# A change to a kernel

A Trainium2 kernel in raw Bass. Each change is traced through the code before it is run; then its result is given, and at the end why.

## The inputs

From the reference program:

~~~python
kernel_name = 'mk_flamingo_gated_d1_seqx_r2_970b48'
~~~

The reference program's inputs, by name, type and shape:

~~~text
x: float32 [2, 2048, 512]
ctx_1024: float32 [2, 77, 512]
mask_BxSxS2_ik0: int32 [2, 2048, 77]
g_xattn: float32 [1]
g_ffn: float32 [1]
L0_xattn_Wq: float32 [512, 512]
L0_xattn_bq: float32 [512]
L0_xattn_Wk: float32 [512, 512]
L0_xattn_bk: float32 [512]
L0_xattn_Wv: float32 [512, 512]
L0_xattn_bv: float32 [512]
L0_xattn_Wo: float32 [512, 512]
L0_xattn_bo: float32 [512]
L0_ffn_gate_w: float32 [8, 512]
L0_ffn_w1: float32 [8, 512, 2048]
L0_ffn_w2: float32 [8, 2048, 512]
~~~

## The kernel

This version passes the check below. Parts that the changes do not touch are left out, as marked.

~~~python
from contextlib import ExitStack
import numpy as np
import concourse.bass as bass
from concourse import mybir
F32 = mybir.dt.float32
F32R = mybir.dt.float32r
BF16 = mybir.dt.bfloat16
I32 = mybir.dt.int32
U32 = mybir.dt.uint32
ALU = mybir.AluOpType
ACT = mybir.ActivationFunctionType
AX = mybir.AxisListType
P = 128
# ... lines 14 to 19 left out
STEPS = BITS // BITS_PER_STEP
# ... lines 21 to 30 left out
def flamingo_layer(nc, x, ctx_in, mask, g_xattn, g_ffn, Wq, bq, Wk, bk, Wv, bv, Wo, bo, gate_w, w1, w2, out):
    B, S, D = x.shape
# ... lines 33 to 35 left out
    KD = D // P
    KF = F // P
    TB = S // P
    NT = B * TB
    Q = 4
    NQ = NT // Q
    QB = NQ // B
    NC = CAP // P
# ... lines 44 to 47 left out
    SCALE = float(D) ** -0.5
    assert JE <= P and D == BANK and CAP == BANK and J <= P and KD == NC == 4 and KF == 16 and B == 2 and E == 8
# ... lines 50 to 52 left out
    xn_rows = [nc.dram_tensor(f"xn_rows{b}", [S, D], F32, kind="Internal").ap() for b in range(B)]
# ... lines 54 to 58 left out
    with whole:
# ... lines 60 to 93 left out
            block_i = choice("block_i", I32)
            part_i = choice("part_i", I32)
        y = keep("y", [P, NC, D], F32)
        onehot = keep("onehot", [P, TB, P], BF16)
        blockhot = keep("blockhot", [P, TB, NC], BF16)
        carried = keep("carried", [P, TB, NC, NV], BF16)
        got = keep("got", [P, NC, NV], F32)
        slot_gate = keep("slot_gate", [P, B, NC], F32)
        slot_row = keep("slot_row", [P, B, NC], U32)
        slot_source = keep("slot_source", [P, NC], U32)
        spare_gate = keep("spare_gate", [P, 1], F32)
        next_gate = keep("next_gate", [P, B, 2, NC], F32)
        next_row = keep("next_row", [P, B, NC], U32)
        no_row = keep("no_row", [P, NC], U32)
        xg = keep("xg", [P, B, NC, D], F32)
        raw1 = keep("raw1", [P, 2, KD, 2 * P], F32)
        raw2 = keep("raw2", [P, 2, D], F32)
        def overlay(name, shape, dt):
            with ExitStack() as there:
                return there.enter_context(nc.sbuf_tensor(name, shape, dt))
        xp = overlay("xp", [P, B, 2, KD, CAP], F32R)
        hid1 = overlay("hid1", [P, KF, CAP], F32)
        hid1_low = keep("hid1_low", [P, KF, CAP], F32R)
        early = ExitStack()
        def first(name, shape, dt, stack=early):
            return stack.enter_context(nc.sbuf_tensor(name, shape, dt))
        with early:
            mean_m = first("mean_m", [P, P], F32)
            bias_rows = first("bias_rows", [3 * KD, P], F32)
            bo_all = first("bo_all", [J, D], F32)
            gate_raw = first("gate_raw", [E, D], F32)
            cols = first("cols", [P, 3 * KD + KD * E], F32)
            ctx_raw = first("ctx_raw", [J, B, D], F32)
            ctxT = first("ctxT", [P, KD, B, J], F32)
            kT = first("kT", [P, KD, BJ], F32)
            vT = first("vT", [P, KD, BJ], F32)
            qkg = first("qkg", [P, KD, B, JE], F32)
            voT = first("voT", [P, KD, B, J], F32)
            projections = ExitStack()
            with projections:
                raw_k, raw_q, raw_v, raw_o, wkT, wvT, woT = (
                    first(n, [P, KD, D], F32, projections)
                    for n in ("raw_k", "raw_q", "raw_v", "raw_o", "wkT", "wvT", "woT"))
            xT = first("xT", [P, 2, KD, Q * P], F32)
            sT = first("sT", [JE, 2, Q * P], F32)
            x1 = first("x1", [P, 2, Q, D], F32)
            xn2 = first("xn2", [P, 2, Q, D], F32)
            sc = first("sc", [P, 2, Q, J], F32)
            ex = first("ex", [P, 2, Q, J], F32)
            gates_raw = first("gates_raw", [P, 2], F32)
            qkc = first("qkc", [P, KD, B, JE], F32)
            cb = first("cb", [P, B, J], F32)
            vo = first("vo", [P, B, D], F32)
            vg = first("vg", [P, B, E], F32)
            mask_i = first("mask_i", [P, NT, J], I32)
            mflag = first("mflag", [P, Q, J], F32)
            mbias = first("mbias", [P, 2, Q, J], F32)
            eT = first("eT", [P, 2, Q * P], F32)
            spare = onehot[:, :, :].rearrange("p (q t) s -> p q (t s)", q=Q)
            xsum = first("xsum", [P, 2, Q], F32)
            xmean = first("xmean", [P, 2, Q], F32)
            xvar = first("xvar", [P, 2, Q], F32)
            st2 = first("st2", [P, Q, 6], F32)
            mv2 = first("mv2", [P, 2, Q, 2], F32)
            norm1 = first("norm1", [P, 2, 2, Q], F32)
            norm2 = first("norm2", [P, 2, 4, Q], F32)
            powers = first("powers", [P, Q], F32)
            smax = first("smax", [P, 2, Q], F32)
            smaxn = first("smaxn", [P, 2, Q], F32)
            rsum = first("rsum", [P, 2, Q], F32)
            rinv = first("rinv", [P, 2, Q], F32)
            xg1 = first("xg1", [P, 2, Q, E], F32)
            lg1 = first("lg1", [P, 2, Q, E], F32)
            vrow_i = first("vrow_i", [P, NT], I32)
            vpar_i = first("vpar_i", [P, 1], I32)
            iota_i = first("iota_i", [P, P], I32)
            x_s = first("x_s", [P, 3, Q, D], F32)
        whl = keep("whl", [P, 2, 2, 14, P], F32R)
        w2hl = keep("w2hl", [P, 4, 2, D], F32R)
# ... lines 173 to 175 left out
        hid0 = overlay("hid0", [P, 4, CAP], F32)
# ... lines 177 to 192 left out
        squares_done = sem("squares_done")
# ... lines 194 to 196 left out
        normed1 = sem("normed1")
# ... lines 198 to 203 left out
        sc_ready = sem("sc_ready")
# ... lines 205 to 265 left out
        def add(name, i, by, after=None):
# ... lines 267 to 303 left out
        def prep_pe(pe):
            pe.wait_ge(consts, 1)
            for n, (name, i, _, after) in enumerate(steps):
# ... lines 307 to 319 left out
                elif name == "ctx":
# ... lines 321 to 323 left out
                elif name.startswith("turn"):
# ... lines 325 to 327 left out
                elif name in ("kT", "vT"):
# ... lines 329 to 335 left out
                elif name == "cb":
# ... lines 337 to 339 left out
                elif name == "mean":
# ... lines 341 to 344 left out
                elif name == "qk":
# ... lines 346 to 350 left out
                elif name == "vo":
# ... lines 352 to 354 left out
                elif name == "voT":
# ... lines 356 to 358 left out
                elif name == "vg":
# ... lines 360 to 364 left out
        def prep_out(eng, mine, is_act):
# ... lines 366 to 375 left out
            for n, (name, i, by, _) in enumerate(steps):
# ... lines 377 to 382 left out
                elif name == "ctx":
                    last = copy(ctxT[:, :, i, :], bk[:, 0:KD * J].rearrange("p (k j) -> p k j", k=KD))
                elif name == "turn_k":
                    last = copy(wkT[:, i, :], bk[:, :])
                elif name == "turn_v":
                    last = copy(wvT[:, i, :], bk[:, :])
                elif name == "turn_o":
                    last = copy(woT[:, i, :], bk[:, :])
                elif name in ("kT", "vT"):
                    eng.wait_ge(prep_act, 1)
                    for h in range(2):
                        c = 2 * i + h
                        at = c + (0 if name == "kT" else KD)
                        last = copy((kT if name == "kT" else vT)[:, c, :], bk[:, h * BJ:(h + 1) * BJ],
                                    bias=cols[:, at:at + 1])
                elif name == "cb":
                    last = copy(cb[:, :, :].rearrange("p b j -> p (b j)"), bk[:, 0:BJ], scale=SCALE)
                elif name == "qk":
# ... lines 401 to 407 left out
                elif name == "mean":
# ... lines 409 to 412 left out
                elif name == "vo":
                    eng.wait_ge(gates_done, 1)
                    eng.wait_ge(consts, 3)
                    eng.tensor_tensor(vo[0:J, i, :], bk[0:J, :], bo_all[:, :], ALU.add).then_inc(vo_sum, 1)
                    eng.wait_ge(vo_sum, i + 1)
                    last = eng.tensor_scalar(vo[0:J, i, :], vo[0:J, i, :], gates[0:J, 0:1], None, ALU.mult)
                elif name == "voT":
                    last = copy(voT[:, :, i, :], bk[:, 0:KD * J].rearrange("p (k j) -> p k j", k=KD))
                elif name == "vg":
                    last = copy(vg[0:J, :, :], bk[0:J, 0:B * E].rearrange("p (b e) -> p b e", b=B))
                last.then_inc(mine, 1)
        turns = []
        for it in range(NQ + 1):
            turns += [("x", it, i) for i in range(Q) if it < NQ]
            turns += [("e", it - 1, 0)] if it >= 1 else []
            turns += [("s", it, 0)] if it < NQ else []
        turn_at = {t: n for n, t in enumerate(turns)}
# ... lines 430 to 436 stand in the diff
            wait(pe, turn_out, turn_at[turn] - 2)
        def attention_pe(pe, between):
            for it in range(NQ + 1):
                q = it
                if q < NQ:
                    pe.wait_ge(x_in[q % 3], 16 * (q // 3 + 1))
                    for i in range(Q):
                        pe_bank_free(pe, ("x", q, i))
                        for k in range(KD):
# ... lines 446 to 452 stand in the diff
                    pe_bank_free(pe, ("e", q, 0))
                    for i in range(Q):
                        last = pe.transpose(turn_bank(("e", q, 0))[0:J, i * P:(i + 1) * P], ex[:, q % 2, i, :],
                                            ident[:, :])
                    last.then_inc(turned, 1)
                q = it
                if q < NQ:
                    b = q // QB
                    if q == 0:
                        wait_evacuated(pe, step_at["mean", 0])
                    pe_bank_free(pe, ("s", q, 0))
                    pe.wait_ge(turn_out, turn_at["x", q, Q - 1] + 1)
                    for k in range(KD):
# ... lines 466 to 475 stand in the diff
                        b = q // QB
                        if i == 0:
                            if q == 0:
                                wait_evacuated(pe, len(steps) - 1)
                            pe.wait_ge(turn_out, turn_at["e", q, 0] + 1)
                            wait(pe, logit_out, q)
                        n = Q * q + i
                        wait(pe, added, n - 1)
                        pe.matmul(O_BANKS[n % 2][:, :], eT[:, q % 2, i * P:(i + 1) * P], vo[:, b, :],
                                  start=True, stop=True).then_inc(weighed, 1)
                        last = pe.matmul(VG_BANK[:, i * E:(i + 1) * E], eT[:, q % 2, i * P:(i + 1) * P], vg[:, b, :],
                                         start=True, stop=True)
                        if i == Q - 1:
                            last.then_inc(routed, 1)
                    q = it
                    if i == 1 and q < NQ:
                        pe.wait_ge(turn_out, turn_at["s", q, 0] + 1)
                        wait(pe, sc_ready, q)
                        for t in range(Q):
# ... lines 495 to 503 stand in the diff
                wait(act, squares_done, q)
                for i in range(Q):
                    last = act.activation(spare[:, i, :], x_s[:, q % 3, i, :], ACT.Copy,
                                          accum_out=xsum[:, q % 2, i:i + 1])
                last.then_inc(x_summed, 1)
                act.wait_ge(x_summed, q + 1)
                act.activation(xmean[:, q % 2, :], xsum[:, q % 2, :], ACT.Copy, scale=-1.0 / D).then_inc(mean_ready, 1)
            def squares(q):
                act.wait_ge(mean_ready, q + 1)
                wait(act, normed1, q - 1)
                for i in range(Q):
                    last = act.activation(spare[:, i, :], x_s[:, q % 3, i, :], ACT.Square,
                                          bias=xmean[:, q % 2, i:i + 1], accum_out=xvar[:, q % 2, i:i + 1])
                last.then_inc(squares_done, 1)
            sums(0)
            for it in range(NQ + 1):
                q = it
                if q < NQ:
                    for i in range(Q):
                        act.wait_ge(turned, turn_at["x", q, i] + 1)
                        if q >= 2:
                            act.wait_ge(turned, turn_at["s", q - 2, 0] + 1)
                        act.activation(xT[:, q % 2, :, i * P:(i + 1) * P],
                                       turn_bank(("x", q, i))[:, :].rearrange("p (k t) -> p k t", k=KD), ACT.Copy)\
                           .then_inc(turn_out, 1)
                q = it - 1
                if q >= 0:
                    act.wait_ge(turned, turn_at["e", q, 0] + 1)
                    wait(act, routed, q - 1)
                    act.wait_ge(consts, 3)
                    act.activation(eT[0:J, q % 2, :], turn_bank(("e", q, 0))[0:J, :], ACT.Copy).then_inc(turn_out, 1)
                if it == CHOOSE_FROM:
# ... lines 536 to 541 stand in the diff
                    act.wait_ge(turned, turn_at["s", q, 0] + 1)
                    wait(act, scored, q - 1)
                    act.activation(sT[:, q % 2, :], turn_bank(("s", q, 0))[0:JE, :], ACT.Copy).then_inc(turn_out, 1)
                    if q + 1 < NQ:
                        sums(q + 1)
                    act.wait_ge(smax_ready, q + 1)
                    if q >= 2:
                        act.wait_ge(turned, turn_at["e", q - 2, 0] + 1)
                        act.wait_ge(added, Q * (q - 1))
                    for i in range(Q):
                        last = act.activation(ex[:, q % 2, i, :], sc[:, q % 2, i, :], ACT.Exp,
                                              bias=smaxn[:, q % 2, i:i + 1], accum_out=rsum[:, q % 2, i:i + 1])
                    last.then_inc(exped, 1)
        def attention_pool(pool):
            own = Tally(pool_own)
            def first_deviations(q):
                s = q % 2
                pool.wait_ge(squares_done, q + 1)
                own.mark(pool.tensor_scalar(norm1[:, s, 0, :], xvar[:, s, :], 1.0 / D, EPS, ALU.mult, ALU.add))
# ... lines 561 to 569 left out
                own.mark(pool.tensor_tensor(nm[:, s, 3, :], nm[:, s, 1, :], nm[:, s, 2, :], ALU.mult))
                pool.wait_ge(pool_own, own.n)
            def mask_biases(q):
                if q == 0:
                    pool.wait_ge(mask_in, 16)
                    wait_evacuated(pool, step_at["cb", 0])
                wait(pool, sc_ready, q - 1)
                wait(pool, mask_ready, q)
                own.mark(pool.tensor_scalar(mflag[:, :, :], mask_i[:, Q * q:Q * q + Q, :], 0.0, MASKED,
                                            ALU.is_equal, ALU.mult))
                pool.wait_ge(pool_own, own.n)
                pool.tensor_tensor(mbias[:, q % 2, :, :], mflag[:, :, :],
                                   cb[:, q // QB, :].unsqueeze(1).to_broadcast([P, Q, J]), ALU.add)\
                    .then_inc(mask_ready, 1)
            mask_biases(0)
            first_deviations(0)
            for it in range(NQ + 1):
                if it + 1 < NQ:
                    mask_biases(it + 1)
                if it == NQ:
                    w1_low_pool(pool, 0, 0, 0)
                    for c in range(NC):
                        gather_pool(pool, 0, 0, c)
                    promote_pool(pool, 0, 0)
                if it == 0:
                    first_deviations(1)
                q = it - 1
                if q >= 0:
                    pool.wait_ge(x1_stats, q + 1)
                    if q >= 2:
                        pool.wait_ge(logit_out, q - 1)
                        pool.wait_ge(xn_out[q % 2], 16 * (q // 2))
                    second_deviations(q)
                    for i in range(Q):
                        if i == Q // 2 and it + 1 < NQ:
                            first_deviations(it + 1)
                        pool.tensor_scalar(xn2[:, q % 2, i, :], x1[:, q % 2, i, :], norm2[:, q % 2, 2, i:i + 1],
                                           norm2[:, q % 2, 3, i:i + 1], ALU.mult, ALU.add).then_inc(normed2, 1)
        def attention_dve(dve, own, between):
            def step(ins):
                own.mark(ins)
                dve.wait_ge(dve_own, own.n)
            def logits_out(q):
# ... lines 613 to 618 left out
                dve.tensor_tensor(logits[:, q // QB, (q % QB) * Q:(q % QB) * Q + Q, :], lg1[:, 1, :, :],
                                  norm2[:, s, 2, :].unsqueeze(2).to_broadcast([P, Q, E]), ALU.mult)\
                   .then_inc(logit_out, 1)
            def weigh(q, i):
                n = Q * q + i
                if i == 0:
                    dve.wait_ge(exped, q + 1)
                    step(dve.reciprocal(rinv[:, q % 2, :], rsum[:, q % 2, :]))
                    if q >= 2:
                        dve.wait_ge(x1_out[q % 2], 16 * (q // 2))
                        dve.wait_ge(normed2, Q * (q - 1))
                dve.wait_ge(weighed, n + 1)
                dve.scalar_tensor_tensor(out=x1[:, q % 2, i, :], in0=O_BANKS[n % 2][:, :],
                                         scalar=rinv[:, q % 2, i:i + 1], in1=x_s[:, q % 3, i, :],
                                         op0=ALU.mult, op1=ALU.add).then_inc(added, 1)
            for it in range(NQ + 1):
                if it >= 2:
# ... lines 636 to 643 stand in the diff
                    dve.wait_ge(scored, q + 1)
                    dve.wait_ge(normed1, q + 1)
                    dve.wait_ge(mask_ready, q + 1)
                    if q >= 1:
                        dve.wait_ge(exped, q)
                    for i in range(Q):
                        last = dve.scalar_tensor_tensor(out=sc[:, q % 2, i, :], in0=bk[:, i, 0:J],
                                                        scalar=norm1[:, q % 2, 1, i:i + 1],
                                                        in1=mbias[:, q % 2, i, :], op0=ALU.mult, op1=ALU.add)
                        own.mark(last) if i < Q - 1 else last.then_inc(sc_ready, 1)
                    dve.wait_ge(sc_ready, q + 1)
                    own.mark(dve.tensor_copy(xg1[:, q % 2, :, :], bk[:, :, J:JE]))
                    dve.wait_ge(dve_own, own.n)
# ... lines 657 to 683 stand in the diff
            for i in range(2):
                eng.wait_ge(x1_out[i], 16 * (NQ // 2))
                eng.wait_ge(xn_out[i], 16 * (NQ // 2))
        NE = TB * E
        N_PIECES = STEPS + 2
        def flat(t):
            return t[:, :, :].rearrange("p t e -> p (t e)")
        def over_tiles(t):
            return t.unsqueeze(1).to_broadcast([P, TB, E])
        def tile_counts(dve, dst, flags):
            with nc.allow_low_precision(reason="counts up to 16"):
                return dve.tensor_reduce(dst, flags, AX.X, ALU.add)
        def choice_act(act, b):
            act.wait_ge(pdiff, b + 1)
            act.activation(flat(pexp), flat(prob), ACT.Exp).then_inc(pexped, 1)
        def choice_start_dve(dve, own, b):
            dve.wait_ge(logit_out, QB * (b + 1))
# ... lines 701 to 705 left out
        def choice_dve(dve, own, b, piece):
# ... lines 707 to 709 left out
            if b == 0 and piece == 0:
                choice_start_dve(dve, own, 0)
            if piece == 0:
# ... lines 713 to 718 left out
            if 1 <= piece <= STEPS:
                s = piece - 1
# ... lines 721 to 728 left out
            if piece < STEPS:
                s = piece
# ... lines 731 to 745 left out
            elif piece == STEPS:
# ... lines 747 to 757 left out
            elif piece == STEPS + 1:
# ... lines 759 to 773 left out
        def running_place(pe, flags, at):
            d, f = CHOICE_BANK[:, at:at + NE], flat(flags)
# ... lines 776 to 779 left out
        def choice_pe(pe, b, piece):
            if piece < STEPS:
                if b == 0 and piece == 0:
                    pe.wait_ge(consts, CONSTS)
                pe.wait_ge(bit_count, b * STEPS + piece + 1)
                total = CHOICE_BANK[:, 0:CANDS * E]
                if b == 0:
                    for t in range(TB):
                        last = pe.matmul(total.rearrange("p (c e) -> p c e", c=CANDS), ones_m[:, :],
                                         atleast[:, :, t, :],
                                         start=(t == 0), stop=(t == TB - 1))
                else:
                    last = pe.matmul(total, ones_m[:, :], count[:, :, :].rearrange("p c e -> p (c e)"),
                                     start=True, stop=True)
                last.then_inc(bit_total, 1)
            elif piece == STEPS:
                pe.wait_ge(pick_in, 3 * b + 1)
                running_place(pe, above, NE)
                pe.wait_ge(pick_in, 3 * b + 2)
                running_place(pe, tied, 0)
                pe.wait_ge(pick_in, 3 * b + 3)
                pe.matmul(CHOICE_BANK[:, 2 * NE:2 * NE + E], ones_m[:, :], count[:, 0, :], start=True, stop=True)\
                  .then_inc(pick_sum, 1)
# ... lines 803 to 815 stand in the diff
        BANK_A, BANK_B, BANK_D, BANK_G = bank[4], bank[5], bank[6], bank[7]
        A11, A12, A22, S1, S2, S3, S4 = range(7)
        B11, B21, B22, T1, T2, T3, T4 = range(7)
        NP = KF // 2
        COMBINED = 5
        U2_IS, U3_IS, C22_IS, C21_IS, C12_IS = range(1, COMBINED + 1)
        P1_IS, P6_IS, P5_IS, P7_IS, P2_IS, P4_IS, P3_IS = range(1, 8)
        V, U2, U3 = (mix[:, i * CAP:(i + 1) * CAP] for i in range(3))
        SUMS, B12_COPY = mix[:, 0:2 * CAP], mix[:, 2 * CAP:2 * CAP + 2 * P]
        SLOTS_AT = {1: 0, 3: 1}
        GATHER_AT = {2: 0, 4: 1}
        TOKENS_AT = {1: 0, 4: 1, 7: 2, 10: 3}
        PROMOTE_AT = 12
        RUN_ON = 2
        def is_plain(e):
            return isinstance(e, int) and e == 0
        def pair_no(e, b, p):
# ... lines 833 to 872 left out
        def wait_w1_slot_free(eng, e, b, p):
# ... lines 874 to 876 left out
            elif isinstance(e, int) and e == 1 and p < 2:
# ... lines 878 to 907 left out
        def w1_low_pool(pool, e, b, p):
            high, low = whl[:, p % 2, HIGH, :, :].bitcast(F32), whl[:, p % 2, LOW, :, :]
            pool.wait_ge(w1_high, pair_no(e, b, p) + 1)
            if is_plain(e):
                for half in range(2):
                    last = pool.tensor_tensor(low[:, 4 * half:4 * half + 4, :].rearrange("p i f -> p (i f)"),
                                              raw1[:, p % 2, 2 * half:2 * half + 2, :].rearrange("p k f -> p (k f)"),
                                              high[:, 4 * half:4 * half + 4, :].rearrange("p i f -> p (i f)"),
                                              ALU.subtract)
                last.then_inc(w1_low, 1)
            else:
                pool.tensor_tensor(low[:, 2 * A11:2 * A11 + 4, :], raw1[:, p % 2, :, 0:P],
                                   high[:, 2 * A11:2 * A11 + 4, :], ALU.subtract)
                pool.tensor_tensor(low[:, 2 * A22:2 * A22 + 2, :], raw1[:, p % 2, 2:4, P:2 * P],
                                   high[:, 2 * A22:2 * A22 + 2, :], ALU.subtract)
                pool.wait_ge(w1_sum_high, pairs_before(e, p) + 1)
                pool.tensor_tensor(low[:, 2 * S1:2 * S1 + 4, :], wsum[:, 0:4, :], high[:, 2 * S1:2 * S1 + 4, :],
                                   ALU.subtract)
                pool.tensor_tensor(low[:, 2 * S3:2 * S3 + 4, :], wsum[:, 4:8, :], high[:, 2 * S3:2 * S3 + 4, :],
                                   ALU.subtract).then_inc(w1_low, 1)
        def wait_w2_slot_free(eng, e, b, f):
            if is_plain(e):
                wait(eng, y_sum, step_no(0, b, f) - 3)
            elif b == 1:
                eng.wait_ge(y_sum, e * 2 * KF + 2 * KF - REUSED - f)
            elif f >= 4:
                eng.wait_ge(y_sum, e * 2 * KF + f - 3)
            elif isinstance(e, int) and e == 1:
# ... lines 936 to 948 left out
        def hidden_pe(pe, b, f, inside=None):
# ... lines 950 to 956 left out
            for k in range(KD):
# ... lines 958 to 962 left out
                if k == 1 and inside is not None:
                    choice_pe(pe, 1, inside)
# ... lines 965 to 983 left out
        def products_pe(pe, e, p):
# ... lines 985 to 1002 left out
            for at, b in SLOTS_AT.items():
                if p == at + 2 and not (isinstance(e, int) and e + 1 == E):
# ... lines 1005 to 1065 left out
        def output_pe(pe, e, b, s, inside=None):
# ... lines 1067 to 1076 left out
            for c in range(NC):
# ... lines 1078 to 1085 left out
                if c == 0 and inside is not None:
                    choice_pe(pe, 1, inside)
# ... lines 1088 to 1104 left out
        def slots_pe(pe, g):
            pe.wait_ge(hot, g + 1)
            for t in range(TB):
                last = pe.matmul(SLOT_BANK[:, 0:NC * NV], onehot[:, t, :],
                                 carried[:, t, :, :].rearrange("p c v -> p (c v)"),
                                 start=(t == 0), stop=(t == TB - 1))
            last.then_inc(slots_sum, 1)
        def hot_dve(dve, e, b):
            g = e * 2 + b
            wait(dve, slots_sum, g)
            lo = slot_lo[:, b, :, bass.ds(e, 1)] if not isinstance(e, int) else slot_lo[:, b, :, e:e + 1]
            hi = slot_hi[:, b, :, bass.ds(e, 1)] if not isinstance(e, int) else slot_hi[:, b, :, e:e + 1]
            va = values[:, b, :, bass.ds(e, 1), :] if not isinstance(e, int) else values[:, b, :, e:e + 1, :]
            dve.tensor_tensor(onehot[:, :, :], iota_slot[:, :].unsqueeze(1).to_broadcast([P, TB, P]),
                              lo.to_broadcast([P, TB, P]), ALU.is_equal)
            dve.tensor_tensor(blockhot[:, :, :], iota_block[:, :].unsqueeze(1).to_broadcast([P, TB, NC]),
                              hi.to_broadcast([P, TB, NC]), ALU.is_equal).then_inc(block_hot, 1)
            dve.wait_ge(block_hot, g + 1)
            dve.tensor_tensor(carried[:, :, :, :], blockhot[:, :, :].unsqueeze(3).to_broadcast([P, TB, NC, NV]),
                              va.to_broadcast([P, TB, NC, NV]), ALU.mult).then_inc(hot, 1)
        def slots_dve(dve, e, b):
            g = e * 2 + b
            dve.wait_ge(slots_sum, g + 1)
            dve.tensor_copy(got[:, :, :], SLOT_BANK[:, 0:NC * NV].rearrange("p (c v) -> p c v", c=NC))\
               .then_inc(slots_got, 1)
            wait(dve, promoted[b], e)
            for c in range(NC):
                wait(dve, gathered[b][c], e * 16)
            dve.wait_ge(slots_got, g + 1)
            dve.tensor_tensor(next_gate[:, b, 0, :], got[:, :, 3], got[:, :, 4], ALU.add)
            dve.tensor_copy(next_gate[:, b, 1, :], got[:, :, 2])
            row = dve.scalar_tensor_tensor(out=next_row[:, b, :], in0=got[:, :, 0], scalar=float(P),
                                           in1=got[:, :, 1], op0=ALU.mult, op1=ALU.add)
            if b == 0:
                row.then_inc(slots_ready, 1)
            else:
                row.then_inc(row_ready, 1)
                dve.wait_ge(row_ready, e + 1)
                dve.tensor_scalar(slot_source[:, :], next_row[:, b, :], float(-b * S), None, ALU.add)\
                   .then_inc(slots_ready, 1)
# ... lines 1145 to 1153 left out
        def gather_pool(pool, e, b, c):
            pool.wait_ge(slots_ready, e * 2 + b + 1)
            if is_plain(e):
                if b == 0:
                    for i in range(2):
                        pool.wait_ge(xn_out[i], 16 * (QB // 2))
            elif isinstance(e, int) and e == 1:
# ... lines 1161 to 1165 left out
            pool.indirect_dma_start(xg[:, b, c, :], None, xn_rows[b],
                                    bass.IndirectOffsetOnAxis(ap=source, axis=0))\
                .then_inc(gathered[b][c], 16)
        def scatter_pool(pool, e, b, c):
            g = e * 2 + b
            pool.wait_ge(y_act if c < 2 else y_dve, g * 2 + c % 2 + 1)
            for other in range(NC):
                wait(pool, scattered[other], g * 16)
            pool.wait_ge(promoted[b], e + 1)
            pool.sem_inc(scatters, 1)
            pool.indirect_dma_start(out_rows, bass.IndirectOffsetOnAxis(ap=slot_row[:, b, c:c + 1], axis=0),
                                    y[:, c, :], None, compute_op=ALU.add).then_inc(scattered[c], 16)
        def tokens_pe(pe, b, c):
            pe.wait_ge(gathered[b][c], 16)
            wait(pe, x_split, b * NC + c - 1)
            for k in range(KD):
                last = pe.transpose(X_BANKS[c % 2][:, k * P:(k + 1) * P], xg[:, b, c, k * P:(k + 1) * P], ident[:, :])
            last.then_inc(x_turned, 1)
        def first_tokens_act(act, c):
            act.wait_ge(x_turned, c + 1)
            act.activation(xp[:, 0, HIGH, :, c * P:(c + 1) * P],
                           X_BANKS[c % 2][:, :].rearrange("p (k t) -> p k t", k=KD), ACT.Copy).then_inc(x_high, 1)
        def split_tokens_dve(dve, b, c):
            src = X_BANKS[c % 2][:, :].rearrange("p (k t) -> p k t", k=KD)
            high, low = xp[:, b, HIGH, :, c * P:(c + 1) * P], xp[:, b, LOW, :, c * P:(c + 1) * P]
            if b == 1:
                dve.wait_ge(x_turned, NC + c + 1)
                dve.tensor_copy(high, src).then_inc(x_high, 1)
            dve.wait_ge(x_high, b * NC + c + 1)
            dve.tensor_tensor(low, src, high.bitcast(F32), ALU.subtract).then_inc(x_split, 1)
        def operand_banks(e, c):
            return (BANK_D, BANK_G) if (isinstance(e, int) and e == 1) or c % 2 else (BANK_A, BANK_B)
        def columns(part, first, last, c):
            return xo[:, part, first:last, :, c * P:(c + 1) * P].rearrange("p i k t -> p (i k) t")
        def operands_pe(pe, e, c):
            banks = operand_banks(e, c)
            no = e * NC - NC + c
            if isinstance(e, int) and e == 1:
# ... lines 1204 to 1208 left out
            elif c == 0:
                pe.wait_ge(c11_act, e * NP - NP)
                pe.wait_ge(combined, (e * NP - NP) * COMBINED)
            elif c == 1:
# ... lines 1213 to 1254 left out
        def choice_piece(b, f):
            return f if b == 0 and 1 <= f < N_PIECES else None
# ... lines 1257 to 1267 left out
        def plain_pe(pe):
            for b in range(B):
                for f in range(KF):
                    if f + 1 < KF:
                        hidden_pe(pe, b, f + 1, 0 if b == 0 and f == 0 else None)
                    if b == 0:
                        if f == SLOTS_1:
                            slots_pe(pe, 1)
                        for c in range(NC):
                            if TURN_1[c] == f:
                                tokens_pe(pe, 1, c)
                    else:
                        if f in SLOTS_2:
                            slots_pe(pe, 2 + SLOTS_2[f])
# ... lines 1282 to 1309 left out
        def plain_dve(dve, own):
            for b in range(B):
                for f in range(KF):
                    if choice_piece(b, f) is not None:
                        choice_dve(dve, own, 1, choice_piece(b, f))
# ... lines 1315 to 1322 left out
                    else:
                        if f == HOT_1:
                            hot_dve(dve, 0, 1)
                        if f == SLOTS_1:
                            slots_dve(dve, 0, 1)
                        for c in range(NC):
                            if TURN_1[c] == f:
                                split_tokens_dve(dve, 1, c)
# ... lines 1331 to 1333 left out
                    if b == 1:
                        if f in HOT_2:
                            hot_dve(dve, 1, HOT_2[f])
                        if f in SLOTS_2:
                            slots_dve(dve, 1, SLOTS_2[f])
# ... lines 1339 to 1344 left out
        def plain_pool(pool):
            for b in range(B):
                for f in range(KF):
                    if f % 2 == 0:
                        w1_low_pool(pool, *next_pair(b, f))
# ... lines 1350 to 1379 left out
        def expert_pe(pe, e, final):
            if not after_plain(e):
                products_pe(pe, e, 0)
            for p in range(NP):
                if p + 1 < NP:
                    products_pe(pe, e, p + 1)
                if p in SLOTS_AT and not final:
                    pe.wait_ge(combined, (pairs_before(e, p) + 1) * COMBINED + U3_IS)
                    slots_pe(pe, e * 2 + 2 + SLOTS_AT[p])
# ... lines 1389 to 1427 left out
        def expert_dve(dve, e, final):
# ... lines 1429 to 1432 left out
            for p in range(NP):
# ... lines 1434 to 1436 left out
                if p in SLOTS_AT and not final:
                    hot_dve(dve, e + 1, SLOTS_AT[p])
# ... lines 1439 to 1442 left out
                if p in SLOTS_AT and not final:
                    slots_dve(dve, e + 1, SLOTS_AT[p])
# ... lines 1445 to 1459 left out
        def expert_pool(pool, e, final):
            for c in range(NC):
                scatter_pool(pool, e - 1, 1, c)
            for p in range(NP):
                new = following_pair(e, p, final)
                if new is not None:
                    w1_low_pool(pool, new[0], 0, new[1])
# ... lines 1467 to 1480 left out
        def _(sp):
            small = [(bias_rows[0:KD, :], bk.rearrange("(c p) -> c p", p=P)),
                     (bias_rows[KD:2 * KD, :], bv.rearrange("(c p) -> c p", p=P)),
                     (bias_rows[2 * KD:3 * KD, :], bq.rearrange("(c p) -> c p", p=P)),
                     (bo_all[:, :], bo.rearrange("(a d) -> a d", a=1).to_broadcast([J, D])),
# ... lines 1486 to 1497 left out
            for q in range(NQ):
                if q + 1 == NQ:
                    load_w1(sp, 0, 0, 1)
                sp.wait_ge(added, Q * q + Q)
                if q + 3 < NQ:
                    sp.dma_start(x_s[:, q % 3, :, :], x_q[q + 3]).then_inc(x_in[q % 3], 16)
                elif q + 3 == NQ:
                    load_w1(sp, 0, 0, 0)
                elif q + 3 == NQ + 1:
# ... lines 1507 to 1510 left out
                sp.dma_start(xn_q[q // QB][q % QB], xn2[:, q % 2, :, :]).then_inc(xn_out[q % 2], 16)
# ... lines 1512 to 1519 left out
        def _(pool):
# ... lines 1521 to 1532 left out
            pool.memset(mean_m[:, :], 1.0 / D).then_inc(consts, 1)
# ... lines 1534 to 1545 left out
            attention_pool(pool)
            for f in range(2):
                w2_low_sub(pool, 0, 0, f)
            w1_low_pool(pool, 0, 0, 1)
            attention_over(pool)
            plain_pool(pool)
            expert_pool(pool, 1, False)
            with pool.Fori(2, E - 1) as e:
                expert_pool(pool, e, False)
            expert_pool(pool, E - 1, True)
        @block.scalar
        def _(act):
            act.wait_ge(lin[6], 32)
            act.activation(gates[:, :], gates_raw[:, :], ACT.Tanh).then_inc(gates_done, 1)
            prep_out(act, prep_act, True)
            attention_act(act)
            act.wait_ge(scored, NQ)
# ... lines 1563 to 1570 stand in the diff
            gelu_act(act, 0, 0)
            attention_over(act)
            plain_act(act)
            expert_act(act, 1, False)
            with act.Fori(2, E - 1) as e:
                expert_act(act, e, False)
            expert_act(act, E - 1, True)
        @block.vector
        def _(dve):
            own = Tally(dve_own)
            prep_out(dve, prep_dve, False)
            dve.wait_ge(iotas, 3)
            for b in range(B):
                own.mark(dve.tensor_copy(values[:, b, :, :, 0],
                                         vrow_i[:, b * TB:(b + 1) * TB].unsqueeze(2).to_broadcast([P, TB, E])))
                own.mark(dve.tensor_copy(values[:, b, :, :, 1],
                                         vpar_i[:, 0:1].unsqueeze(2).to_broadcast([P, TB, E])))
            own.mark(dve.tensor_copy(iota_slot[:, :], iota_i[:, :]))
            own.mark(dve.tensor_scalar(iota_block[:, :], iota_i[:, 0:NC], 1.0, None, ALU.add))
            dve.wait_ge(consts, CONSTS)
# ... lines 1591 to 1600 stand in the diff
            expert_dve(dve, 1, False)
            with dve.Fori(2, E - 1) as e:
                expert_dve(dve, e, False)
            expert_dve(dve, E - 1, True)
# ... lines 1605 to 1614 stand in the diff
            expert_pe(pe, 1, False)
            with pe.Fori(2, E - 1) as e:
                expert_pe(pe, e, False)
            expert_pe(pe, E - 1, True)
INPUTS = ["x", "ctx_1024", "mask_BxSxS2_ik0", "g_xattn", "g_ffn", "L0_xattn_Wq", "L0_xattn_bq", "L0_xattn_Wk",
          "L0_xattn_bk", "L0_xattn_Wv", "L0_xattn_bv", "L0_xattn_Wo", "L0_xattn_bo", "L0_ffn_gate_w", "L0_ffn_w1",
          "L0_ffn_w2"]
def kernel(**inputs):
    import concourse.bacc as bacc
    from concourse.bass_utils import run_bass_kernel_spmd
    nc = bacc.Bacc("TRN2", target_bir_lowering=False, num_devices=1)
    arrays, args = {}, []
    for name in INPUTS:
        a = np.ascontiguousarray(inputs[name])
        arrays[f"in_{name}"] = a
        args.append(nc.dram_tensor(f"in_{name}", a.shape, mybir.dt.from_np(a.dtype), kind="ExternalInput").ap())
    shape = inputs["x"].shape
# ... lines 1632 to 1635 left out
~~~

## The check

Each version is built for the chip and then run in the instruction-level simulator with its race detector on. The run must end, and the outputs must be finite and agree with the reference within bounds. A version can fail by a data race, a semaphore race, a deadlock, NaN or inf, wrong values, a read of memory that it has not written, or a refusal by the build. The simulator fills memory that was never written with NaN and refuses most reads of bytes that still belong to an earlier tile. The race detector takes semaphore waits and drains, with what follows from them, as order. Queue order serves between TensorE's matmuls and transposes, except in the row-tile case below; on another engine it does not order a compute instruction's write after an earlier compute instruction's read, whatever the distance. It also counts as data races, when nothing orders them, two engines on one PSUM bank and 32-partition quadrant, reads included; two matmuls from different row tiles of one tiling mode into one bank and quadrant; and two Pool instructions in which different Q7 cores both read or both write the same 16 partitions, the cores being counted from each operand's start partition. A wait on an engine's compute instruction covers its earlier compute instructions. Most reads of SBUF or PSUM bytes last written under another tensor's name are refused, padding included.

## Change 1, to the kernel above

~~~diff
--- before.py
+++ after.py
@@ -430,7 +430,7 @@
         T_BANKS = (2, 3, 4)
         O_BANKS = (bank[0], bank[1])
         VG_BANK, SC_BANK, CHOICE_BANK = bank[5], bank[6], bank[7]
-        CHOOSE_FROM, PLACES = QB + 1, 3
+        CHOOSE_FROM, PLACES = QB + 1, 6
         def turn_bank(turn):
             return bank[T_BANKS[turn_at[turn] % 3]]
         def pe_bank_free(pe, turn):
@@ -446,7 +446,13 @@
                             last = pe.transpose(turn_bank(("x", q, i))[:, k * P:(k + 1) * P],
                                                 x_s[:, q % 3, i, k * P:(k + 1) * P], ident[:, :])
                         last.then_inc(turned, 1)
-                between(it - 1, 1)
+                        if i == 1:
+                            between(it - 1, 3)
+                    between(it - 1, 4)
+                if it == NQ:
+                    pe.wait_ge(sc_ready, NQ)
+                    for c in (0, 1):
+                        tokens_pe(pe, 0, c)
                 q = it - 1
                 if q >= 0:
                     pe.wait_ge(exped, q + 1)
@@ -466,10 +472,8 @@
                         last = pe.matmul(turn_bank(("s", q, 0))[0:JE, :], qkc[:, k, b, :], xT[:, q % 2, k, :],
                                          start=(k == 0), stop=(k == KD - 1))
                         if k == 2:
-                            between(it - 1, 2)
+                            between(it - 1, 5)
                     last.then_inc(turned, 1)
-                else:
-                    between(it - 1, 2)
                 for i in range(Q):
                     q = it - 1
                     if q >= 0:
@@ -495,9 +499,11 @@
                             last = pe.transpose(SC_BANK[:, t * JE:(t + 1) * JE], sT[:, q % 2, t * P:(t + 1) * P],
                                                 ident[0:JE, 0:JE])
                         last.then_inc(scored, 1)
-                    if i == 1:
-                        between(it, 0)
-            between(NQ, 1)
+                    if i >= 1:
+                        between(it, i - 1)
+                    if i == 1 and it == NQ:
+                        for c in (2, 3):
+                            tokens_pe(pe, 0, c)
         def attention_act(act):
             def sums(q):
                 act.wait_ge(x_in[q % 3], 16 * (q // 3 + 1))
@@ -536,6 +542,8 @@
                     choice_act(act, 0)
                 if it == NQ:
                     w1_high_act(act, 0, 0, 0)
+                    for c in range(NC):
+                        first_tokens_act(act, c)
                 q = it
                 if q < NQ:
                     squares(q)
@@ -636,8 +644,15 @@
                     logits_out(it - 2)
                 between(it, 0)
                 if 0 <= it - 1 < NQ:
+                    if it == NQ:
+                        for c in (0, 1):
+                            split_tokens_dve(dve, 0, c)
                     for i in (0, 1):
                         weigh(it - 1, i)
+                    if it == NQ:
+                        for c in (2, 3):
+                            split_tokens_dve(dve, 0, c)
+                between(it, 1)
                 q = it
                 if q < NQ:
                     bk = SC_BANK[:, 0:Q * JE].rearrange("p (i j) -> p i j", i=Q)
@@ -657,27 +672,25 @@
                     step(dve.tensor_reduce(smax[:, q % 2, :], sc[:, q % 2, :, :], AX.X, ALU.max))
                     dve.tensor_scalar(smaxn[:, q % 2, :], smax[:, q % 2, :], -1.0, None, ALU.mult)\
                        .then_inc(smax_ready, 1)
+                between(it, 2)
                 q = it - 1
                 if 0 <= q < NQ:
                     for i in range(2, Q):
                         weigh(q, i)
-                between(it, 1)
-                if it == NQ:
-                    hot_dve(dve, 0, 0)
-                    slots_dve(dve, 0, 0)
+                between(it, 3)
                 if 0 <= q < NQ:
                     if q >= 1:
                         dve.wait_ge(x1_stats, q)
                     for i in range(Q):
                         dve.wait_ge(added, Q * q + i + 1)
                         own.mark(dve.bn_stats(st2[:, i, :], x1[:, q % 2, i, :]))
+                        if i == 1:
+                            between(it, 4)
                     dve.wait_ge(dve_own, own.n)
                     for i in range(Q):
                         last = dve.bn_aggr(mv2[:, q % 2, i, :], st2[:, i, :])
                         own.mark(last) if i < Q - 1 else last.then_inc(x1_stats, 1)
-                between(it, 2)
-            for c in (0, 1):
-                split_tokens_dve(dve, 0, c)
+                between(it, 5)
             logits_out(NQ - 1)
         def attention_over(eng):
             eng.wait_ge(logit_out, NQ)
@@ -803,13 +816,25 @@
         def beside_attention(do):
             def between(it, place):
                 at = (it - CHOOSE_FROM) * PLACES + place
-                if it == NQ and place > 0:
-                    pieces = range(at, N_PIECES) if place == 1 else ()
+                if 0 <= at < N_PIECES + 2:
+                    do(at)
+            return between
+        def first_choice_dve(dve, own):
+            def do(piece):
+                if piece < N_PIECES:
+                    choice_dve(dve, own, 0, piece)
+                elif piece == N_PIECES:
+                    hot_dve(dve, 0, 0)
                 else:
-                    pieces = range(at, at + 1) if 0 <= at < N_PIECES else ()
-                for piece in pieces:
-                    do(0, piece)
-            return between
+                    slots_dve(dve, 0, 0)
+            return do
+        def first_choice_pe(pe):
+            def do(piece):
+                if piece < N_PIECES:
+                    choice_pe(pe, 0, piece)
+                elif piece == N_PIECES:
+                    slots_pe(pe, 0)
+            return do
         H_BANKS = (bank[4], bank[5])
         Y_BANKS = (bank[0], bank[1], bank[2], bank[3])
         X_BANKS, SLOT_BANK = (bank[6], bank[7]), bank[7]
@@ -1563,8 +1588,6 @@
             for f in range(2):
                 w2_high_act(act, 0, 0, f)
             w1_high_act(act, 0, 0, 1)
-            for c in range(NC):
-                first_tokens_act(act, c)
             choice_act(act, 1)
             act.activation(spare_gate[:, :], gates[:, 0:1], ACT.Gelu)
             act.wait_ge(added, Q * NQ)
@@ -1591,10 +1614,8 @@
             for s in range(1, STEPS):
                 own.mark(dve.tensor_scalar(bit_table[:, s, :, :], bit_table[:, 0, :, :], BITS_PER_STEP * s, None,
                                            ALU.logical_shift_right))
-            attention_dve(dve, own, beside_attention(lambda b, n: choice_dve(dve, own, b, n)))
+            attention_dve(dve, own, beside_attention(first_choice_dve(dve, own)))
             choice_start_dve(dve, own, 1)
-            for c in (2, 3):
-                split_tokens_dve(dve, 0, c)
             choice_dve(dve, own, 1, 0)
             split_hidden_dve(dve, 0, 0)
             plain_dve(dve, own)
@@ -1605,10 +1626,7 @@
         @block.tensor
         def _(pe):
             prep_pe(pe)
-            attention_pe(pe, beside_attention(lambda b, n: choice_pe(pe, b, n)))
-            slots_pe(pe, 0)
-            for c in range(NC):
-                tokens_pe(pe, 0, c)
+            attention_pe(pe, beside_attention(first_choice_pe(pe)))
             hidden_pe(pe, 0, 0)
             pe.wait_ge(logit_out, NQ)
             plain_pe(pe)
~~~

### Trace

1. Hunks in order.
 - `PLACES` goes 3 to 6, renumbering the pieces.
 - `attention_pe`: `between(it - 1, 1)` becomes places 3 and 4 around the x turns. At `it == NQ` there is a new `sc_ready` wait and `tokens_pe` c=0,1 (X_BANKS 6 and 7, `gathered`, `x_split`, `x_turned`), placed before the "e" turn.
 - `attention_pe`, "s" turn: place 2 becomes 5, and its `else` branch goes.
 - `attention_pe`, tail: places 0..2 are called at i=1..3, the closing `between(NQ, 1)` goes, and `tokens_pe` c=2,3 comes after i==1 at `it == NQ`.
 - `attention_act`: `first_tokens_act` c=0..3 follows `w1_high_act` at `it == NQ`.
 - `attention_dve`: splits c=0,1 come before `weigh(7,0)` and c=2,3 after `weigh(7,1)`, places are renumbered, and `hot_dve`/`slots_dve` become pieces.
 - `beside_attention`: one piece per place, with two extra pieces for hot and slots.
 - Scalar, vector and tensor blocks: the old token calls and `slots_pe(pe, 0)` are removed.

2. Numbers. S is 2048, from the shape of `x`. "counts up to 16" suggests TB=16, giving NT=32, NQ=8, QB=4, CHOOSE_FROM=5. STEPS is printed only as `BITS // BITS_PER_STEP`, whose values are left out. Plain pieces with `1 <= f < N_PIECES` over KF=16 keep N_PIECES at 16 or less. These numbers size the walk, but the order within the last trip, `it == NQ`, does not depend on them.

3. Do PE and DVE meet the pieces in one order?
 - PE in trip it calls places 3, 4, 5 of it-1, then 0, 1, 2 of it.
 - DVE calls 0..5 of it.
 - Both give 0, 1, 2, 3, 4, 5 per it, so `at` rises by one each time: 0 at it=5 place 0, 6 at it=6 place 0, 12 at it=7 place 0.
 - In trip 8 PE skips places 3..5 of it=7 (at=15..17), since 3 and 4 sit under `q < NQ` and 5 under the "s" turn. That is harmless if the last piece, N_PIECES+1, is at most 14. STEPS is unseen, so this stays unsettled and carries no weight.

4. Bank 7: `slots_pe` writes SLOT_BANK, which is also CHOICE_BANK. It waits `hot` 1, and `hot_dve` follows all of DVE's choice pieces on that queue, so DVE's reads of CHOICE_BANK are covered. `tokens_pe` c=1 overwrites the bank after `gathered[0][1]`. That comes after `slots_ready`, which follows `dve.wait_ge(slots_got, g + 1)`. Ordered.

5. Bank 6: does `pe.wait_ge(sc_ready, NQ)` cover all SC_BANK readers? `sc_ready` is on the last `scalar_tensor_tensor`, and the `xg1` copy out of `bk[:, :, J:JE]` follows it. That wait alone does not cover the copy. Only the `gathered` wait inside `tokens_pe` could, so its producer has to be followed.

6. Who fills `gathered[0][0]` for `tokens_pe(pe, 0, 0)`? `attention_pool` is untouched by the diff:
 - `if it == NQ:` `w1_low_pool(pool, 0, 0, 0)`, then `gather_pool(pool, 0, 0, c)`.
 - Pool issues its queue in order, and a wait at its head holds what follows. `w1_low_pool` opens with `pool.wait_ge(w1_high, pair_no(e, b, p) + 1)`.
 - Gather 0 therefore needs `w1_high` at `pair_no(0,0,0)+1`, at least 1 for pair 0.

7. Who raises `w1_high` for pair 0? The only printed call is `w1_high_act(act, 0, 0, 0)` under `if it == NQ:` in `attention_act`. Its body is left out, but its name and its pairing with `w1_low_pool`'s read of `high` make it the writer of `whl` HIGH. The later `w1_high_act(act, 0, 0, 1)` is the next pair and comes after attention. In trip 8 the Scalar queue runs first, with q=7: `act.wait_ge(turned, turn_at["e", q, 0] + 1)`, then the `eT` copy, and only then `w1_high_act`.

8. Who raises `turned` to `turn_at["e", 7, 0] + 1`?
 - "e",7 is the last entry of `turns`. For it=NQ only that entry is added.
 - Its increment is `last.then_inc(turned, 1)` after the `ex` transposes in PE's trip 8.
 - In the new code those stand below `if it == NQ: pe.wait_ge(sc_ready, NQ)` and `for c in (0, 1): tokens_pe(pe, 0, c)`.
 - `tokens_pe` increments `x_turned`, not `turned`, so it cannot fill the count.

9. The ring in full:
 - PE stands at `pe.wait_ge(gathered[b][c], 16)` for c=0.
 - Pool stands at `w1_high` before the gather.
 - Scalar stands at `turned` for "e",7 before `w1_high_act`.
 - The "e",7 transposes stand behind PE's wait.

 Could an earlier trip break it? `gathered[0]` is filled only by `gather_pool`, whose first printed call with b=0 is this one, so its count is 0 on arrival. `slots_ready` may be met already in trip 7, but Pool reaches trip 8's gather only after `w1_low_pool`. The PE lookahead that the Trainium skill describes for TensorE pulls only LDWEIGHTS forward; matmuls stay in program order, so the transposes cannot pass the wait.

10. Did the old order have this ring? PE ran `tokens_pe` after all of `attention_pe`, so "e",7 had been turned before any `gathered` wait. The removal moved that wait ahead of its own cause.

11. Remaining places.
 - DVE's splits c=0,1 wait `x_high`, from `first_tokens_act`, which also sits behind the stuck Scalar wait. DVE therefore stops before `weigh(7,0)`, a consequence of the same stop.
 - PE tokens c=2 would need `x_split` 1, fed by DVE before `weigh(7,0)`. The O matmuls n=28 and 29 need `added` 27 and 28, which trip 7 supplies. No second ring appears.
 - For bank 6, the `gathered` chain passes through `turned` of "e",7 and `exped`, hence past the `xg1` copy, but that chain is exactly the one that cannot complete.
 - The b=1 choice in bank 7 waits `bit_count`, raised by DVE after all the splits, which themselves wait `x_high`. Ordered.

12. Weighing. The three-way wait in trip NQ depends on program order alone, so it is met on every schedule, before any output is complete. The one unseen point is the bodies of `w1_high_act` and `pair_no`. The bank 6 question is not reached as a race. The forecast is that PE, Pool and Scalar wait on one another for ever in the last attention trip.

Verdict before the run: it deadlocks (chance of passing: 5 in 100).

### Result

The version failed with a data race.

~~~text
RaceCondition: Single-core race (core 0)
WRITE(onehot) without proper synchronization with prior op WRITE(onehot) which is Activation instruction #162, but this WRITE is only synchronized with Activation instructions through #157.
Prior Instruction I-1965 : ACT Activation wait:S[normed1]>=6 out=[dt.bfloat16@onehot_set:[[2048, 128], [1, 512]], dt.float32@xvar_set+4:[[8, 128], [1, 1]]] in=[dt.float32@x_s_set+2048:[[6144, 128], [1, 512]], dt.float32@xmean_set+4:[[8, 128], [1, 1]], 1, 0] func=ActivationFunctionType.Square 
Current Instruction I-4235 : DVE TensorTensor out=[dt.bfloat16@onehot_set:[[2048, 128], [1, 2048]]] in=[dt.bfloat16@iota_slot_set:[[128, 128], [0, 16], [1, 128]], dt.bfloat16@slot_lo_set:[[256, 128], [8, 16], [0, 128]]] op=AluOpType.is_equal 
~~~

## Trying a fix

`I-1965` is `squares(7)`, i=0: `normed1>=6`, `x_s_set+2048` and `xvar_set+4` give q=7. It writes `spare`, a view of `onehot`. `I-4235` is the first write in `hot_dve(dve, 0, 0)`, now a piece. #157 is likely the x(7,0) copy, which PE awaited before x(7,3). That places `hot_dve` at place 0 of trip 7, before DVE's own `normed1` 8 wait; formerly it ran in trip NQ. The piece numbering of `first_choice_dve` set this off. DVE needs `squares_done` at NQ, the last write through `spare`; waiting at the piece keeps its place. Steps 6 to 9 of the trace also hold: the "e",7 transposes stand behind `tokens_pe`, whose gather needs them through `w1_high`. That block must follow them.

~~~diff
--- before.py
+++ after.py
@@ -450,8 +450,4 @@
                             between(it - 1, 3)
                     between(it - 1, 4)
-                if it == NQ:
-                    pe.wait_ge(sc_ready, NQ)
-                    for c in (0, 1):
-                        tokens_pe(pe, 0, c)
                 q = it - 1
                 if q >= 0:
@@ -462,4 +458,8 @@
                                             ident[:, :])
                     last.then_inc(turned, 1)
+                if it == NQ:
+                    pe.wait_ge(sc_ready, NQ)
+                    for c in (0, 1):
+                        tokens_pe(pe, 0, c)
                 q = it
                 if q < NQ:
@@ -825,4 +825,5 @@
                     choice_dve(dve, own, 0, piece)
                 elif piece == N_PIECES:
+                    dve.wait_ge(squares_done, NQ)
                     hot_dve(dve, 0, 0)
                 else:
~~~

The `squares_done` wait orders every `spare` write before `hot_dve`. `squares(7)` needs only DVE work of trip 6, so the wait can be met. With "e",7 turned first, Scalar reaches `w1_high_act`, Pool gathers and PE's token waits can end. PE's `exped` 8 wait then also covers the `xg1` read of bank 6. The remaining risk lies in unseen waits of `promote_pool`, `logits_out` and `w1_high_act`, and in orders that the moved pieces no longer supply; passing is more likely than not. Chance of passing: 77 in 100.

The patched version passed the check.

The pass confirms that the race is gone and that the patched version ends; it was not run on a chip. The `squares_done` wait cures the race. Moving `tokens_pe` c=0,1 below the "e",7 transposes breaks the traced ring, but no run tested that hunk alone. Given up: `hot_dve` ahead of Scalar's last Squares, and those tokens ahead of "e",7. The kept `sc_ready` wait is redundant behind `exped` 8. Reading #157 rests on the printed order.

## Why change 1 failed

The rule comes from the check: only semaphore waits and drains, with what follows from them, order two engines. Before the change the call followed `weigh(7, …)`, whose `dve.wait_ge(exped, q + 1)` came after `squares(7)` on Scalar.

Results on a chip could be wrong: engines are unsynchronized, as the Trainium skill says, and a late Square would overwrite the one-hot matrix that `slots_pe` reads (not run).

The trace in hindsight. No step visited `onehot`. Step 1 recorded only that "`hot_dve`/`slots_dve` become pieces", and step 4 checked bank 7 alone. The printed `spare = onehot` line and the `exped` wait that the moved call left behind would have exposed the hazard.

Step 12 forecast the deadlock, but the race arises first, before trip 8. Steps 6 to 9 hold on the printed lines if step 7 is right that `w1_high_act`, whose body is left out, raises `w1_high`, but no run shows the ring: the first run stopped before it, and the patched version turns "e",7 ahead of the token waits.

Step 3 was wrong that the unseen number of pieces carries no weight: it decides where `hot_dve` runs, and with N_PIECES at 13 or less `hot_dve` precedes the `normed1` wait of trip 7. Step 2's TB=16 is confirmed by the 2048-element row.

To carry over. When a call moves earlier on its engine, list every buffer it reads or writes, follow each to its aliases, and check which waits it has left behind against other engines' accesses to those bytes, wherever one of the two is a write. In PSUM, two reads of one bank and quadrant count as well.
